# A change to a kernel

A Trainium2 kernel in raw Bass for eight cores. Each change is traced through the code before it is run; then its result is given, and at the end why.

## The inputs

From the reference program:

~~~python
kernel_name = 'mk_seq_preln_d1_jaxref_1024_a85ac7'
def setup_inputs(seed: int = 0):
    np.random.seed(seed)
    _w = jnp.asarray
    def _L0_attn_setup():
        import jax, jax.numpy as jnp
        import numpy as np
        N_HEAD = 16
        key = jax.random.key(seed)
        ks = jax.random.split(key, 5)
        B, T, C = (4, 1024, 1024)
        d = C // N_HEAD
        x = jax.random.normal(ks[0], (B, T, C), dtype=jnp.float32)
        w_attn = jax.random.normal(ks[1], (C, 3 * C), dtype=jnp.float32) * 0.02
        w_proj = jax.random.normal(ks[2], (C, C), dtype=jnp.float32) * 0.02
        embk = 0.02 * jax.random.normal(ks[3], (T, d), dtype=jnp.float32)
        embv = 0.02 * jax.random.normal(ks[4], (T, d), dtype=jnp.float32)
        return {'x': x, 'w_attn': w_attn, 'w_proj': w_proj, 'embk': embk, 'embv': embv}
    _L0_attn_in = _L0_attn_setup()
    def _L0_ffn_setup():
        import jax, jax.numpy as jnp
        import numpy as np
        B, S, D, H, E = (4, 2048, 1024, 2048, 8)
        key = jax.random.key(seed)
        ks = jax.random.split(key, 8)
        scale = 0.02
        return {'x': jax.random.normal(ks[0], (B, S, D), dtype=jnp.float32), 'Wr': jax.random.normal(ks[1], (D, E), dtype=jnp.float32) * scale, 'br': jnp.zeros((E,), dtype=jnp.float32), 'W1': jax.random.normal(ks[2], (E, D, H), dtype=jnp.float32) * scale, 'b1': jnp.zeros((E, H), dtype=jnp.float32), 'W2': jax.random.normal(ks[3], (E, H, D), dtype=jnp.float32) * scale, 'b2': jnp.zeros((E, D), dtype=jnp.float32)}
    _L0_ffn_in = _L0_ffn_setup()
    _d = {
        "L0_attn_x": _L0_attn_in["x"],
        "L0_attn_w_attn": _L0_attn_in["w_attn"],
        "L0_attn_w_proj": _L0_attn_in["w_proj"],
        "L0_attn_embk": _L0_attn_in["embk"],
        "L0_attn_embv": _L0_attn_in["embv"],
        "L0_ffn_Wr": _L0_ffn_in["Wr"],
        "L0_ffn_br": _L0_ffn_in["br"],
        "L0_ffn_W1": _L0_ffn_in["W1"],
        "L0_ffn_b1": _L0_ffn_in["b1"],
        "L0_ffn_W2": _L0_ffn_in["W2"],
        "L0_ffn_b2": _L0_ffn_in["b2"],
    }
    _x0 = _d["L0_attn_x"]
    _d["L0_attn_x"] = jax.random.normal(jax.random.fold_in(jax.random.key(seed), 1), (8, 2048, 1024), dtype=_x0.dtype)
    del _x0
    return _d
~~~

## The kernel

This version passes the check below. Parts that the changes do not touch are left out, as marked.

~~~python
import numpy as np
import ml_dtypes
import concourse.bass as bass
import concourse.mybir as mybir
from concourse.bass_utils import run_bass_kernel_spmd
from concourse.bass import AP
from contextlib import ExitStack
F32 = mybir.dt.float32
U32 = mybir.dt.uint32
I32 = mybir.dt.int32
BF16 = mybir.dt.bfloat16
AF = mybir.ActivationFunctionType
ALU = mybir.AluOpType
AXX = mybir.AxisListType.X
T = 2048
C = 1024
NT = 16
HD = 2048
NE = 8
NEGBIG = -1.0e30
NV = 256
NU = 128
ND = 1024
NK = 1152
WR = 1280
PAD = 384
NSLOT = 8
R_AHEAD = 10
Y_LAG = 8
NB = 15
NA = 8
XW = 1040
OUT = 1 << 20
NCONST = 13 * 16
NCROW = 8 + 7 + 64 + NB
WP = 4
class Ring:
    def __init__(self, size):
        self.at = {}
        self.uses = [0] * size
        self.n = 0
    def take(self, key):
        k = self.n % len(self.uses)
        self.n += 1
        self.at[key] = (k, self.uses[k])
        self.uses[k] += 1
def first_key(i):
    return max(0, (i - 8) * 128)
def chunks(n):
    return [(c, min(c + 512, n)) for c in range(0, n, 512)]
def projection_order():
    order = [("xtr", t, 0) for t in range(4)]
    for g in range(4):
        groups = [("q", g, p) for p in range(8)] + [("k", g, p) for p in range(8)] + [("v", g, s) for s in range(8)]
        for n, group in enumerate(groups):
            order.append(group)
            if g < 3 and n in (3, 8, 13, 18):
                order.append(("xtr", 4 * g + 4 + (n - 3) // 5, 0))
    return order
def distances(i):
    return min(i + 1, 8) * 128
def attention_order():
    order = [("r", v, c) for v in range(R_AHEAD) for c in range(len(chunks(distances(v // 16))))]
    order += [("rw", u, 0) for u in range(R_AHEAD // 2)] + [("rd", 0, 0), ("rd", 1, 0)]
    pending = None
    for n in range(NV + Y_LAG + 20):
        keys = range(len(chunks((n // 16 + 1) * 128)) if n < NV else 0)
        ahead = range(len(chunks(distances((n + R_AHEAD) // 16))) if n + R_AHEAD < NV else 0)
        groups = range((n - 2) // 128 + 1 if 0 <= n - 2 < NV else 0)
        for c in range(4):
            if c in keys:
                order.append(("qk", n, c))
            if c in ahead:
                order.append(("r", n + R_AHEAD, c))
            if c == 0 and 0 <= n - 1 < NV:
                order.append(("exp", n - 1, 0))
            if c in groups:
                order.append(("t", (n - 2, c), 0))
                if pending:
                    order.append(("av", pending, 0))
                pending = (n - 2, c)
        if n == NV + 2:
            order.append(("av", pending, 0))
        w = n - Y_LAG
        if 0 <= w < NV:
            order.append(("yrel", w, 0))
            if w % 8 == 7:
                order.append(("ys", w // 16, w % 16 // 8))
        if n % 2 == 1:
            if n + R_AHEAD < NV:
                order.append(("rw", (n + R_AHEAD) // 2, 0))
        else:
            m = n // 2
            if m + 2 < NU:
                order.append(("rd", m + 2, 0))
            if 0 <= m - 1 < NU:
                order.append(("pw", m - 1, 0))
            if 0 <= m - 2 < NU:
                order.append(("bt", m - 2, 0))
        i, e = divmod(n - Y_LAG - 15, 16)
        if 0 <= i < NT:
            if e == 0:
                order.append(("xl", i, 0))
            elif e == 2:
                order += [("yt", i, 0), ("proj", i, 0)]
            elif e == 4:
                order += [("nsc", i, 0), ("norm", i, 0), ("xst", i, 0)]
            elif e == 6:
                order.append(("xt", i, 0))
            elif e == 8:
                order.append(("lg", i, 0))
    return order
def build():
    nc = bass.Bass("TRN2", target_bir_lowering=False)
    x_in = nc.dram_tensor("x", [T, C], F32, kind="ExternalInput").ap()
    w_attn = nc.dram_tensor("w_attn", [C, 3 * C], F32, kind="ExternalInput").ap()
    w_proj = nc.dram_tensor("w_proj", [C, C], F32, kind="ExternalInput").ap()
    ekr_in = nc.dram_tensor("ekr", [64, ND], F32, kind="ExternalInput").ap()
    evr_in = nc.dram_tensor("evr", [ND, 64], F32, kind="ExternalInput").ap()
    wr_in = nc.dram_tensor("wr", [128, 64], F32, kind="ExternalInput").ap()
    br_in = nc.dram_tensor("br", [1, NE], F32, kind="ExternalInput").ap()
    w1_in = nc.dram_tensor("w1", [NE * 128, 8 * HD], F32, kind="ExternalInput").ap()
    b1_in = nc.dram_tensor("b1", [NE * 128, 16], F32, kind="ExternalInput").ap()
    w2_in = nc.dram_tensor("w2", [NE * 128, 16 * C], F32, kind="ExternalInput").ap()
    b2_in = nc.dram_tensor("b2", [NE, C], F32, kind="ExternalInput").ap()
    eye_bf = nc.dram_tensor("eye_bf", [128, 128], BF16, kind="ExternalInput").ap()
    crow_in = nc.dram_tensor("crow", [1, NCROW], F32, kind="ExternalInput").ap()
    pcol_in = nc.dram_tensor("pcol", [128, 2], F32, kind="ExternalInput").ap()
    tokid_in = nc.dram_tensor("tokid", [128, NT], I32, kind="ExternalInput").ap()
    upper_in = nc.dram_tensor("upper", [128, 128], BF16, kind="ExternalInput").ap()
    y_out = nc.dram_tensor("y", [T, C], F32, kind="ExternalOutput").ap()
    xs_w = nc.dram_tensor("xs", [NB * 256, XW // 2], I32, kind="Internal").ap()
    xs = xs_w.bitcast(BF16)
    btab = nc.dram_tensor("btab", [40, C], BF16, kind="Internal").ap()
    x_spill = nc.dram_tensor("x_spill", [T, C], F32, kind="Internal").ap()
    rs = nc.dram_tensor("rs", [NSLOT * 2 * 128, WR], BF16, kind="Internal").ap()
    bm = nc.dram_tensor("bm", [NSLOT * 2 * 128, WR], BF16, kind="Internal").ap()
# ... lines 138 to 162 left out
    with ExitStack() as gctx:
        E = gctx.enter_context
        def sem(name):
            return E(nc.semaphore(name))
        eye_sb = E(nc.sbuf_tensor("eye_sb", [128, 128], BF16))
        upper_sb = E(nc.sbuf_tensor("upper_sb", [128, 128], BF16))
        onesm_sb = E(nc.sbuf_tensor("onesm_sb", [128, 128], BF16))
        crow_sb = E(nc.sbuf_tensor("crow_sb", [128, NCROW], F32))
        pcol_sb = E(nc.sbuf_tensor("pcol_sb", [128, 2], F32))
        tokid_sb = E(nc.sbuf_tensor("tokid_sb", [128, NT], I32))
        br_sb = E(nc.sbuf_tensor("br_sb", [128, NE], F32))
        wr_sb = E(nc.sbuf_tensor("wr_sb", [128, 64], BF16))
        ekr_sb = E(nc.sbuf_tensor("ekr_sb", [128, ND], BF16))
        evf_sb = E(nc.sbuf_tensor("evf_sb", [128, 64], F32))
        st_sb = E(nc.sbuf_tensor("st_sb", [128, 64], F32))
        cst_sb = E(nc.sbuf_tensor("cst_sb", [128, 8], F32))
        mx_sb = E(nc.sbuf_tensor("mx_sb", [128, 2 * 16], F32))
        sum_sb = E(nc.sbuf_tensor("sum_sb", [128, 2 * 16], F32))
        ysc_sb = E(nc.sbuf_tensor("ysc_sb", [128, 2 * 16], F32))
        lg_sb = E(nc.sbuf_tensor("lg_sb", [128, 128], F32))
        xt_sb = E(nc.sbuf_tensor("xt_sb", [128, 2 * C], F32))
# ... lines 184 to 200 left out
        s_tab = sem("s_tab")
        s_exp = sem("s_exp")
        s_pw = [sem(f"s_pw{k}") for k in range(4)]
        s_bt = [sem(f"s_bt{k}") for k in range(3)]
        s_av = sem("s_av")
        s_yr = sem("s_yr")
        s_ysd = sem("s_ysd")
        s_ys = sem("s_ys")
        s_wp = sem("s_wp")
        s_xq = [sem(f"s_xq{k}") for k in range(2)]
        s_spill = [sem(f"s_spill{k}") for k in range(2)]
        s_xn2 = sem("s_xn2")
        s_btab = sem("s_btab")
        s_bst = sem("s_bst")
        s_bld = sem("s_bld")
        s_rt = sem("s_rt")
        s_rexp = sem("s_rexp")
        s_rank = sem("s_rank")
        s_scat = sem("s_scat")
        s_wf = [sem(f"s_wf{k}") for k in range(2)]
        s_w1 = [sem(f"s_w1{k}") for k in range(2)]
        s_w2 = [sem(f"s_w2{k}") for k in range(2)]
        s_b1 = [sem(f"s_b1{k}") for k in range(2)]
        s_xb = [sem(f"s_xb{k}") for k in range(3)]
        s_meta = [sem(f"s_meta{k}") for k in range(4)]
        s_xg = [sem(f"s_xg{k}") for k in range(3)]
        s_h = sem("s_h")
        s_relu = sem("s_relu")
        s_o = sem("s_o")
        s_ev = sem("s_ev")
        s_y = [sem(f"s_y{k}") for k in range(3)]
        with ExitStack() as actx:
            A = actx.enter_context
            q_sb = A(nc.sbuf_tensor("q_sb", [128, NT * XW], BF16))
            pt_sb = A(nc.sbuf_tensor("pt_sb", [128, 3 * 1024], BF16))
            neg_sb = A(nc.sbuf_tensor("neg_sb", [128, 128], BF16))
            evr_sb = A(nc.sbuf_tensor("evr_sb", [128, 8 * 64], BF16))
            gap_sb = A(nc.sbuf_tensor("gap_sb", [128, 128], BF16))
            k_sb = A(nc.sbuf_tensor("k_sb", [128, 8 * T], BF16))
            v_sb = A(nc.sbuf_tensor("v_sb", [128, 16 * C], BF16))
            with ExitStack() as p1:
                B = p1.enter_context
                xnT = B(nc.sbuf_tensor("xnT", [128, 2 * 8 * 512], BF16))
                wqkv_sb = B(nc.sbuf_tensor("wqkv_sb", [128, 8 * 3072], BF16))
                xn_sb = B(nc.sbuf_tensor("xn_sb", [128, 2 * C], BF16))
                zero_sb = B(nc.sbuf_tensor("zero_sb", [128, WR // 2], BF16))
                fill_sb = B(nc.sbuf_tensor("fill_sb", [128, XW], BF16))
                btab_sb = B(nc.sbuf_tensor("btab_sb", [40, C], BF16))
                bt32_sb = B(nc.sbuf_tensor("bt32_sb", [40, C], F32))
            rel_sb = A(nc.sbuf_tensor("rel_sb", [128, 6 * (PAD + NK)], BF16))
            prv_sb = A(nc.sbuf_tensor("prv_sb", [128, 4 * ND], BF16))
            p_sb = A(nc.sbuf_tensor("p_sb", [128, 2 * 2 * T], BF16))
            bt_sb = A(nc.sbuf_tensor("bt_sb", [128, 6 * ND], BF16))
            s_sb = A(nc.sbuf_tensor("s_sb", [128, 2 * T], F32))
            wproj_sb = A(nc.sbuf_tensor("wproj_sb", [128, 8 * C], BF16))
            y_sb = A(nc.sbuf_tensor("y_sb", [128, C], BF16))
            yT_sb = A(nc.sbuf_tensor("yT_sb", [128, C], BF16))
            ps_s = [A(nc.psum_tensor(f"ps_s{k}", [128, 512], F32)) for k in range(4)]
            ps_t = [A(nc.psum_tensor(f"ps_t{k}", [128, 1024], BF16)) for k in range(2)]
            ps_y = [A(nc.psum_tensor(f"ps_y{k}", [128, 512], F32)) for k in range(2)]
        with ExitStack() as fctx:
            A = fctx.enter_context
            hT_sb = A(nc.sbuf_tensor("hT_sb", [128, 2 * 4096], BF16))
            xg_sb = A(nc.sbuf_tensor("xg_sb", [128, 3 * 2 * C], F32))
            w_sb = A(nc.sbuf_tensor("w_sb", [128, 2 * 32768], BF16))
            ohx_sb = A(nc.sbuf_tensor("ohx_sb", [40, NB * 128], BF16))
            bias_sb = A(nc.sbuf_tensor("bias_sb", [40, C], BF16))
            b1_sb = A(nc.sbuf_tensor("b1_sb", [128, 2 * 16], F32))
            xb_sb = A(nc.sbuf_tensor("xb_sb", [128, 3 * 2 * C], BF16))
            meta_sb = A(nc.sbuf_tensor("meta_sb", [128, 4 * 4], I32))
            d_sb = A(nc.sbuf_tensor("d_sb", [128, 128], F32))
            pr_sb = A(nc.sbuf_tensor("pr_sb", [128, 128], F32))
            oh_sb = A(nc.sbuf_tensor("oh_sb", [128, 128], BF16))
            r16_sb = A(nc.sbuf_tensor("r16_sb", [128, 5 * 16], F32))
            r8_sb = A(nc.sbuf_tensor("r8_sb", [128, 4 * 8], F32))
            cmp_sb = A(nc.sbuf_tensor("cmp_sb", [128, 8 * 23], F32))
            eb_sb = A(nc.sbuf_tensor("eb_sb", [128, 3 * NB], F32))
            pos_sb = A(nc.sbuf_tensor("pos_sb", [128, NT], U32))
            widx_sb = A(nc.sbuf_tensor("widx_sb", [128, NB], U32))
        steps = [(n % 2) * NA + n // 2 for n in range(NB)]
        last_group = max(grp_no, key=grp_no.get)
        N_MS = 10
        N_NEG = NSLOT * 2 * 16
        q_f = q_sb[:].bitcast(F32).tensor
        q_i = q_sb[:].bitcast(I32).tensor
        def xt(i):
            return xt_sb[:, (i % 2) * C:(i % 2 + 1) * C]
        def xn(i):
            return xn_sb[:, (i % 2) * C:(i % 2 + 1) * C]
        ekr32 = v_sb[:, 0:2 * ND].bitcast(F32)
        evr32 = v_sb[:, 2 * ND:2 * ND + 1024].bitcast(F32)
        def xn2(i):
            return q_sb[:, i * XW:i * XW + C]
        def qT(v):
            i, h = divmod(v, 16)
            return q_sb[64 * (h % 2):64 * (h % 2) + 64, i * XW + h // 2 * 128:i * XW + (h // 2 + 1) * 128]
        def kT(v, a, b):
            h = v % 16
            return k_sb[64 * (h % 2):64 * (h % 2) + 64, h // 2 * T + a:h // 2 * T + b]
        def rel(v, a, b):
            o = v % 6 * (PAD + NK) + PAD
            return rel_sb[:, o + a:o + b]
        def prv(v, a, b):
            o = v % 4 * ND
            return prv_sb[:, o + a:o + b]
        def pw(v, a, b):
            o = v % 4 * T
            return p_sb[:, o + a:o + b]
        def bt(v):
            o = v % 6 * ND
            return bt_sb[:, o:o + ND]
        def sums(v):
            o = v // 16 % 2 * 16 + v % 16
            return sum_sb[:, o:o + 1]
        def neg_max(v, n):
            o = v % 4 * 8 + n
            return mx_sb[:, o:o + 1]
        def key_chunks(v):
            return chunks((v // 16 + 1) * 128)
        def count(u, ring, by=16):
            return by * (u // ring + 1)
        def w1(q, k0, k1):
            return w_sb[:, q * 32768 + k0 * HD:q * 32768 + k1 * HD]
        def w2(q, m0, m1):
            return w_sb[:, q * 32768 + 16384 + m0 * C:q * 32768 + 16384 + m1 * C]
        def xb(n):
            return xb_sb[:, (n % 3) * 2 * C:(n % 3 + 1) * 2 * C]
        def hT(n, m):
            return hT_sb[:, (n % 2) * 4096 + m * 256:(n % 2) * 4096 + (m + 1) * 256]
        def xg(n, half):
            o = (n % 3 * 2 + half) * C
            return xg_sb[:, o:o + C]
        def meta_gate(n, half):
            o = (n % 4 * 2 + half) * 2
            return meta_sb[:, o:o + 1].bitcast(F32)
        def meta_token(n, half):
            o = (n % 4 * 2 + half) * 2
            return meta_sb[:, o + 1:o + 2].bitcast(U32)
        def per_tile(t):
            return t.rearrange("p (i e) -> p i e", e=8)
        def spread_e(t16):
            return AP(t16.tensor, t16.offset, [t16.ap[0], [1, NT], [0, 8]])
        def spread_i(t8):
            return AP(t8.tensor, t8.offset, [t8.ap[0], [0, NT], [1, 8]])
        iota8 = crow_sb[:, 0:8]
        thr7 = crow_sb[:, 8:15]
        low88 = crow_sb[:, 15:79]
        bidx = crow_sb[:, 79:79 + NB]
        mx16, sum16, gate16, v16, pos16 = [r16_sb[:, k * 16:(k + 1) * 16] for k in range(5)]
        nb8, end8, s8, n8 = [r8_sb[:, k * 8:(k + 1) * 8] for k in range(4)]
        eb, same, wf = [eb_sb[:, k * NB:(k + 1) * NB] for k in range(3)]
        ps_rank = ps_y[1]
        ps_o = [ps_t[0][:].bitcast(F32), ps_t[1][:].bitcast(F32), ps_y[0][:], ps_y[1][:]]
        def bank_done(eng, key):
            k, use = bank_of[key]
            eng.wait_ge(s_free[k], use + 1)
        def bank_ready(eng, key):
            k, use = bank_of[key]
            eng.wait_ge(s_full[k], use + 1)
            return k
        def tbank_ready(eng, key):
            k, use = tbanks.at[key]
            eng.wait_ge(s_tfull[k], use + 1)
            return k
        def first_stage_over(eng):
            bank_ready(eng, ("v", 3, 7))
            eng.wait_ge(s_neg, 2 * N_NEG)
            eng.wait_ge(s_zero, N_NEG)
            eng.wait_ge(s_xsz, 16 * 2 * NB)
            eng.wait_ge(s_bst, 16)
        def sync_prog(sp):
# ... lines 372 to 382 left out
            sp.wait_ge(s_fill, 2)
            for b in range(2 * NB):
                sp.dma_start(out=xs_w[b * 128:(b + 1) * 128, :], in_=fill_sb[:].bitcast(I32)).then_inc(s_xsz, 16)
            for kind, u, b in stage2:
                i = u // 8 if kind in ("rw", "rd", "pw", "bt") else u
                if kind in ("rw", "rd", "pw", "bt"):
                    lo, n = first_key(i), (i + 1) * 128
                    nn, nd = n - lo, distances(i)
                    slot = (u % NSLOT) * 2 * 128 * WR
                    dram_skew = [[WR - 1, 128], [128 * WR, 2], [1, nn]]
                if kind == "rw":
                    for v in (2 * u, 2 * u + 1):
                        for c in range(len(chunks(nd))):
                            bank_done(sp, ("r", v, c))
                    if u >= NSLOT:
                        sp.wait_ge(s_rd[(u - NSLOT) % 3], count(u - NSLOT, 3))
                    sp.dma_start(out=AP(rs.tensor, slot + 128 + ND - nd, [[WR, 128], [128 * WR, 2], [1, nd]]),
                                 in_=AP(prv_sb[:].tensor, (u % 2) * 2 * ND, [[4 * ND, 128], [ND, 2], [1, nd]])
                                 ).then_inc(s_rw[u % 4], 16)
                elif kind == "rd":
                    sp.wait_ge(s_rw[u % 4], count(u, 4))
                    if u == 0:
                        sp.wait_ge(s_neg, 2 * N_NEG)
# ... lines 406 to 411 left out
                elif kind == "pw":
                    sp.wait_ge(s_exp, 2 * u + 2)
                    if u == 0:
                        sp.wait_ge(s_zero, N_NEG)
                    if u >= NSLOT:
                        sp.wait_ge(s_bt[(u - NSLOT) % 3], count(u - NSLOT, 3, 32))
                    sp.dma_start(out=AP(bm.tensor, slot + WR - 1 - nn, dram_skew),
                                 in_=AP(p_sb[:].tensor, (u % 2) * 2 * T + lo, [[4 * T, 128], [T, 2], [1, nn]])
                                 ).then_inc(s_pw[u % 4], 16)
                elif kind == "bt":
                    sp.wait_ge(s_pw[u % 4], count(u, 4))
                    if u >= 3:
                        sp.wait_ge(s_yr, 2 * u - 4)
                    for hh in range(2):
                        row = ((u % NSLOT) * 2 + hh) * 128
# ... lines 427 to 441 left out
            sp.wait_ge(s_scat, 16 * NT)
            for n, b in enumerate(steps):
                if n >= 4:
                    sp.wait_ge(s_y[(n - 4) % 3], 32 * ((n - 4) // 3 + 1))
# ... lines 446 to 455 left out
            for k in range(3):
                sp.wait_ge(s_y[k], 32 * ((NB - k + 2) // 3))
        def scalar_prog(act):
            act.wait_ge(s_ms, N_MS)
            def norm_scale(n):
                o = (n % 2) * 32
                act.wait_ge(s_st, 3 * (n + 1))
                act.activation(st_sb[:, o + 16:o + 17], st_sb[:, o + 14:o + 15], AF.Ln, bias=cst_sb[:, 0:1]).then_inc(s_rs, 1)
                act.wait_ge(s_rs, 2 * n + 1)
                act.activation(st_sb[:, o + 15:o + 16], st_sb[:, o + 16:o + 17], AF.Exp, bias=cst_sb[:, 2:3],
                               scale=cst_sb[:, 1:2]).then_inc(s_rs, 1)
# ... lines 467 to 487 left out
            for kind, u, b in stage2:
                if kind == "r":
                    if u == 0 and b == 0:
                        first_stage_over(act)
                    elif u >= 4 and u % 2 == 0 and b == 0:
                        act.wait_ge(s_rw[(u // 2 - 2) % 4], count(u // 2 - 2, 4))
                    a, e = chunks(distances(u // 16))[b]
                    k = bank_ready(act, ("r", u, b))
                    act.copy(prv(u, a, e), ps_s[k][:, 0:e - a]).then_inc(s_free[k], 1)
                elif kind == "exp":
                    i = u // 16
                    last = len(key_chunks(u)) - 1
                    if u >= 4:
                        act.wait_ge(s_pw[(u // 2 - 2) % 4], count(u // 2 - 2, 4))
                        tbank_ready(act, ("t", (u - 4, (u - 4) // 128)))
                    if u % 16 == 0 and i >= 2:
# ... lines 504 to 506 left out
                    act.activation(pw(u, 0, n), s_sb[:, u % 2 * T:u % 2 * T + n], AF.Exp, bias=neg_max(u, last),
                                   scale=-1.0, accum_out=sums(u)).then_inc(s_exp, 1)
                elif kind == "t" and grp_no[u] % 3 == 2:
                    copy_group(act, act.copy, u)
# ... lines 511 to 533 left out
        def copy_group(eng, copy, key):
            n = grp_no[key]
            v, g = key
            w = min(8, v // 16 + 1 - 8 * g) * 128
            k = tbank_ready(eng, ("t", key))
            if n >= 3:
                eng.wait_ge(s_av, n - 2)
            copy(pt_sb[:, (n % 3) * 1024:(n % 3) * 1024 + w], ps_t[k][:, 0:w]).then_inc(s_tfree[k], 1)
        def vector_prog(dve):
# ... lines 543 to 555 left out
            def norm_stats(n, src):
                o = (n % 2) * 32
                dve.bn_stats(st_sb[:, o:o + 6], src[:, 0:512]).then_inc(s_st, 1)
                dve.bn_stats(st_sb[:, o + 6:o + 12], src[:, 512:1024]).then_inc(s_st, 1)
                dve.wait_ge(s_st, 3 * n + 2)
                dve.bn_aggr(st_sb[:, o + 13:o + 15], st_sb[:, o:o + 12]).then_inc(s_st, 1)
            def norm_tile(t):
                o = (t % 2) * 32
                dve.wait_ge(s_x[t % 2], 16 * (t // 2 + 1))
                norm_stats(t, xt(t))
                dve.wait_ge(s_rs, 2 * t + 2)
                if t >= 2:
                    tbank_ready(dve, ("xtr", t - 2))
                dve.tensor_scalar(xn(t), xt(t), st_sb[:, o + 13:o + 14], st_sb[:, o + 15:o + 16],
                                  ALU.subtract, ALU.mult).then_inc(s_xn, 1)
            ev_last = AP(evf_sb[:].tensor, 0, [[64, 128], [0, 8], [1, 64]])
            norm_tile(0)
            for kind, g, p in stage1:
                if kind == "xtr" and g + 1 < NT:
                    norm_tile(g + 1)
                    if g == 3:
# ... lines 577 to 580 left out
                elif kind == "v":
                    k = bank_ready(dve, (kind, g, p))
                    o = (4 * g + p // 2) * C + (p % 2) * 512
                    if g == 0 and p == 0:
                        dve.wait_ge(s_tab, 2)
                    dve.tensor_tensor(v_sb[:, o:o + 512].rearrange("p (h d) -> p h d", d=64),
# ... lines 587 to 590 left out
            for kind, u, b in stage2:
                if kind == "qk":
# ... lines 593 to 595 left out
                    if b == 0:
                        dve.wait_ge(s_rd[u // 2 % 3], count(u // 2, 3))
                        if u >= 2:
                            dve.wait_ge(s_exp, u - 1)
                        else:
                            dve.wait_ge(s_tab, 3)
                    else:
                        bank_done(dve, ("qk", u, b - 1))
                    k = bank_ready(dve, ("qk", u, b))
                    if e <= lo:
                        zero = rel(u, -1, 0)
                        bias = AP(zero.tensor, zero.offset, [zero.ap[0], [0, e - a]])
                    else:
                        bias = rel(u, a - lo, e - lo)
                    dve.tensor_tensor_reduce(s_sb[:, u % 2 * T + a:u % 2 * T + e], ps_s[k][:, 0:e - a], bias, -1.0,
                                             3.0e38 if b == 0 else neg_max(u, b - 1), ALU.add, ALU.min,
                                             neg_max(u, b)).then_inc(s_free[k], 1)
                elif kind == "t" and grp_no[u] % 3 != 2:
                    copy_group(dve, dve.tensor_copy, u)
                elif kind == "ys":
                    i = u
                    tot = sum_sb[:, (i % 2) * 16 + 8 * b:(i % 2) * 16 + 8 * b + 8]
                    inv = ysc_sb[:, b * 16:b * 16 + 8]
                    dve.wait_ge(s_yr, 16 * i + 8 * b + 8)
                    if i >= 1:
                        tbank_ready(dve, ("yt", i - 1))
# ... lines 622 to 655 left out
            dve.wait_ge(s_rt, 5)
            dve.tensor_tensor(per_tile(oh_sb[:]), spread_i(iota8), spread_e(v16), ALU.is_equal).then_inc(s_rt, 1)
            dve.wait_ge(s_rexp, 1)
            dve.tensor_reduce(sum16, per_tile(pr_sb[:]), axis=AXX, op=ALU.add).then_inc(s_rt, 1)
# ... lines 660 to 688 left out
            dve.wait_ge(s_rt, 20)
            dve.tensor_reduce(pos16, per_tile(lg_sb[:]), axis=AXX, op=ALU.add).then_inc(s_rt, 1)
            dve.wait_ge(s_rt, 21)
            dve.tensor_copy(pos_sb[:], pos16).then_inc(s_rt, 1)
            ind = cmp_sb[:, 0:7 * NB].rearrange("p (b e) -> p b e", e=7)
            dve.tensor_tensor(ind, AP(end8.tensor, end8.offset, [end8.ap[0], [0, NB], [1, 7]]),
                              AP(bidx.tensor, bidx.offset, [bidx.ap[0], [1, NB], [0, 7]]), ALU.is_le).then_inc(s_rt, 1)
            dve.wait_ge(s_rt, 23)
            dve.tensor_reduce(eb, ind, axis=AXX, op=ALU.add).then_inc(s_rt, 1)
            dve.memset(same, 0.0).then_inc(s_rt, 1)
            dve.wait_ge(s_rt, 25)
            dve.tensor_tensor(same[:, 1:NA], eb[:, 1:NA], eb[:, 0:NA - 1], ALU.is_equal).then_inc(s_rt, 1)
            dve.tensor_tensor(same[:, NA + 1:NB], eb[:, NA + 1:NB], eb[:, NA:NB - 1], ALU.is_equal).then_inc(s_rt, 1)
            dve.wait_ge(s_rt, 27)
            dve.tensor_scalar(wf, same, float(OUT), pcol_sb[:, 0:1], ALU.mult, ALU.add).then_inc(s_rt, 1)
            dve.wait_ge(s_rt, 28)
            dve.scalar_tensor_tensor(widx_sb[:], eb, 128.0, wf, ALU.mult, ALU.add).then_inc(s_rt, 1)
            dve.tensor_scalar(ohx_sb[:].rearrange("p (b t) -> p b t", t=128),
                              AP(eb.tensor, eb.offset, [[3 * NB, 40], [1, NB], [0, 128]]),
                              pcol_sb[0:40, 1:2], None, ALU.is_equal).then_inc(s_rt, 1)
            for n in range(NB):
                dve.wait_ge(s_xg[n % 3], 32 * (n // 3 + 1))
                for half in range(2):
                    for dc in range(2):
                        dve.wait_ge(s_o, 4 * n + 2 * half + dc + 1)
# ... lines 714 to 716 left out
        def tensor_prog(pe):
            def bank_free(key):
                k, use = bank_of[key]
                if use > 0:
                    pe.wait_ge(s_free[k], use)
                return k
            def tbank_free(key):
                k, use = tbanks.at[key]
                if use > 0:
                    pe.wait_ge(s_tfree[k], use)
                return k
            def transposes(key, src, n):
                k = tbank_free(key)
                for cb in range(n):
                    ins = pe.transpose(ps_t[k][:, cb * 128:(cb + 1) * 128], src[:, cb * 128:(cb + 1) * 128], eye_sb[:])
                ins.then_inc(s_tfull[k], 1)
            pe.wait_ge(s_const, NCONST)
            for kind, g, p in stage1:
# ... lines 735 to 738 left out
                if p == 0:
                    pe.wait_ge(s_wq["qkv".index(kind)], 128)
                if kind == "q" and p == 0:
                    for t in range(4 * g, 4 * g + 4):
                        tk, use = tbanks.at[("xtr", t)]
                        pe.wait_ge(s_tfree[tk], use + 1)
                k = bank_free((kind, g, p))
                for kk in range(8):
                    xcol = (g % 2) * 4096 + kk * 512
                    if kind == "v":
                        ins = pe.matmul(ps_s[k][:], xnT[:, xcol + (p // 2) * 128:xcol + (p // 2 + 1) * 128],
                                        wqkv_sb[:, kk * 3072 + 2 * C + (p % 2) * 512:kk * 3072 + 2 * C + (p % 2 + 1) * 512],
                                        start=(kk == 0), stop=(kk == 7))
                    else:
                        wcol = kk * 3072 + (C if kind == "k" else 0) + p * 128
                        ins = pe.matmul(ps_s[k][:], wqkv_sb[:, wcol:wcol + 128], xnT[:, xcol:xcol + 512],
                                        start=(kk == 0), stop=(kk == 7))
# ... lines 756 to 760 left out
            for kind, u, b in stage2:
# ... lines 762 to 772 left out
                elif kind == "t":
                    v, g = u
                    pe.wait_ge(s_exp, v + 1)
                    transposes(("t", u), pw(v, g * 1024, (g + 1) * 1024), min(8, v // 16 + 1 - 8 * g))
                elif kind == "av":
# ... lines 778 to 780 left out
                    pe.wait_ge(s_tfree[tk], use + 1)
                    opens = h % 8 == 0 and g == 0
                    if opens and i >= 1:
                        pe.wait_ge(s_ys, 2 * (i - 1) + h // 8 + 1)
                    o = (grp_no[u] % 3) * 1024
                    for j in range(min(8, i + 1 - 8 * g)):
                        col = (8 * g + j) * C + h * 64
                        ins = pe.matmul(ps_y[h // 8][:, (h % 8) * 64:(h % 8 + 1) * 64], pt_sb[:, o + j * 128:o + (j + 1) * 128],
                                        v_sb[:, col:col + 64], start=(opens and j == 0), stop=False, skip_group_check=True)
                    ins.then_inc(s_av, 1)
                elif kind == "yrel":
                    i, h = divmod(u, 16)
                    nt = distances(i) // 128
                    pe.wait_ge(s_bt[u // 2 % 3], count(u // 2, 3, 32))
                    for j in range(nt):
                        ins = pe.matmul(ps_y[h // 8][:, (h % 8) * 64:(h % 8 + 1) * 64], bt(u)[:, j * 128:(j + 1) * 128],
                                        evr_sb[:, (8 - nt + j) * 64:(9 - nt + j) * 64], start=False,
                                        stop=(h % 8 == 7 and j == nt - 1), skip_group_check=True)
                    ins.then_inc(s_yr, 1)
                elif kind == "yt":
                    pe.wait_ge(s_ys, 2 * u + 2)
# ... lines 802 to 819 left out
                    pe.wait_ge(s_tfree[tk], use + 1)
                    k = bank_free(("lg", u))
                    for kk in range(8):
                        ins = pe.matmul(ps_s[k][:, 0:8], yT_sb[:, kk * 128:(kk + 1) * 128], wr_sb[:, kk * 8:(kk + 1) * 8],
                                        start=(kk == 0), stop=(kk == 7))
                    ins.then_inc(s_full[k], 1)
            pe.wait_ge(s_rt, 6)
            pe.matmul(ps_rank[:, 0:128], upper_sb[:], oh_sb[:], start=True, stop=False, skip_group_check=True)
            for d in range(1, 17):
                ins = pe.matmul(ps_rank[:, d * 8:136], onesm_sb[:], oh_sb[:, 0:(17 - d) * 8],
                                start=False, stop=(d == 16), skip_group_check=True)
            ins.then_inc(s_rank, 1)
            def onehot(n):
                b = steps[n]
                return ohx_sb[:, b * 128:(b + 1) * 128]
            def second(n):
                q = n % 2
                if n == 0:
                    pe.wait_ge(s_wf[1], 16 * WP)
                else:
                    pe.wait_ge(s_w2[q], 16 * WP * ((n + 1) // 2))
                pe.wait_ge(s_relu, 16 * n + 16)
                for half in range(2):
                    for dc in range(2):
                        if n >= 1:
                            pe.wait_ge(s_ev, 4 * (n - 1) + 2 * half + dc + 1)
                        for m in range(16):
                            pe.matmul(ps_o[2 * half + dc], hT(n, m)[:, half * 128:(half + 1) * 128],
                                      w2(q, m, m + 1)[:, dc * 512:(dc + 1) * 512], start=(m == 0), stop=False)
                        pe.matmul(ps_o[2 * half + dc], onehot(n), bias_sb[:, dc * 512:(dc + 1) * 512],
                                  start=False, stop=True).then_inc(s_o, 1)
            pe.wait_ge(s_rt, 30)
            pe.wait_ge(s_bld, 16)
            for k in range(2):
                pe.wait_ge(s_free[k], banks.uses[k])
                pe.wait_ge(s_free[2 + k], rbanks.uses[k])
            for n in range(NB):
                q = n % 2
                if n == 0:
                    pe.wait_ge(s_wf[0], 16 * WP)
                else:
                    pe.wait_ge(s_w1[q], 16 * WP * ((n + 1) // 2))
                pe.wait_ge(s_xb[n % 3], 32 * (n // 3 + 1))
                for m in range(16):
                    if m % 2 == 0 and 16 * n + m >= 8:
                        pe.wait_ge(s_relu, 16 * n + m - 6)
                    for kk in range(8):
                        ins = pe.matmul(ps_s[m // 2 % 4][:, m % 2 * 256:m % 2 * 256 + 256],
                                        w1(q, kk, kk + 1)[:, m * 128:(m + 1) * 128],
                                        xb(n)[:, kk * 256:(kk + 1) * 256], start=(kk == 0), stop=(kk == 7))
                    ins.then_inc(s_h, 1)
                if n >= 1:
                    second(n - 1)
            second(NB - 1)
        def gpsimd_prog(gp):
            gp.dma_start(out=eye_sb[:], in_=eye_bf).then_inc(s_const, 16)
            gp.dma_start(out=ekr32[0:64, :], in_=ekr_in).then_inc(s_const, 16)
            gp.dma_start(out=ekr32[64:128, :], in_=ekr_in).then_inc(s_const, 16)
            for j in range(3):
# ... lines 879 to 881 left out
                if j == 0:
# ... lines 883 to 888 left out
                    gp.dma_start(out=tokid_sb[:], in_=tokid_in).then_inc(s_const, 16)
                    gp.dma_start(out=br_sb[:], in_=AP(br_in.tensor, 0, [[0, 128], [1, NE]])).then_inc(s_const, 16)
                    gp.dma_start(out=wr_sb[:], in_=wr_in).then_inc(s_const, 16)
                    for r in (0, 32):
# ... lines 893 to 895 left out
            gp.wait_ge(s_const, NCONST)
            gp.tensor_copy(btab_sb[0:8, :], bt32_sb[0:8, :]).then_inc(s_btab, 1)
            gp.tensor_copy(btab_sb[32:40, :], bt32_sb[32:40, :]).then_inc(s_btab, 1)
            gp.wait_ge(s_btab, 3)
            gp.tensor_tensor(bt32_sb[32:40, :], bt32_sb[32:40, :], btab_sb[32:40, :], ALU.subtract).then_inc(s_btab, 1)
            gp.wait_ge(s_btab, 4)
            gp.tensor_copy(btab_sb[32:40, :], bt32_sb[32:40, :]).then_inc(s_btab, 1)
            gp.wait_ge(s_btab, 5)
            gp.dma_start(out=btab, in_=btab_sb[:]).then_inc(s_bst, 16)
            first_stage_over(gp)
            for k in range(8):
                gp.dma_start(out=wproj_sb[:, k * C:(k + 1) * C], in_=w_proj[k * 128:(k + 1) * 128, :]).then_inc(s_wp, 16)
            bank_ready(gp, ("qk", NV - 1, len(key_chunks(NV - 1)) - 1))
            for k in range(WP):
                gp.dma_start(out=w1(0, 8 // WP * k, 8 // WP * (k + 1)), in_=w1_in[0:128, 16384 // WP * k:16384 // WP * (k + 1)]
                             ).then_inc(s_wf[0], 16)
            gp.wait_ge(s_av, len(grp_no))
            for k in range(WP):
                gp.dma_start(out=w2(0, 16 // WP * k, 16 // WP * (k + 1)), in_=w2_in[0:128, 16384 // WP * k:16384 // WP * (k + 1)]
                             ).then_inc(s_wf[1], 16)
            reg_sorted = gp.to_reg(NB * 256 - 1)
            reg_expert = gp.to_reg(NE * 128 - 1)
            reg_token = gp.to_reg(T - 1)
            gp.wait_ge(s_xsz, 16 * 2 * NB)
            gp.wait_ge(s_rt, 22)
            for i in range(NT):
                gp.indirect_dma_start(xs_w, bass.IndirectOffsetOnAxis(pos_sb[:, i:i + 1], 0),
                                      q_sb[:, i * XW:(i + 1) * XW].bitcast(I32), None,
                                      bounds_check=reg_sorted, oob_is_err=False).then_inc(s_scat, 16)
            def weights1(n):
                b = steps[n]
                for k in range(WP):
                    gp.indirect_dma_start(w1(n % 2, 8 // WP * k, 8 // WP * (k + 1)), None, w1_in,
                                          bass.IndirectOffsetOnAxis(widx_sb[:, b:b + 1], 0), element_offset=16384 // WP * k,
                                          bounds_check=reg_expert, oob_is_err=False).then_inc(s_w1[n % 2], 16)
            def weights2(n):
                b = steps[n]
                for k in range(WP):
                    gp.indirect_dma_start(w2(n % 2, 16 // WP * k, 16 // WP * (k + 1)), None, w2_in,
                                          bass.IndirectOffsetOnAxis(widx_sb[:, b:b + 1], 0), element_offset=16384 // WP * k,
                                          bounds_check=reg_expert, oob_is_err=False).then_inc(s_w2[n % 2], 16)
            def biases1(n):
                b = steps[n]
                gp.indirect_dma_start(b1_sb[:, n % 2 * 16:n % 2 * 16 + 16], None, b1_in,
                                      bass.IndirectOffsetOnAxis(widx_sb[:, b:b + 1], 0),
                                      bounds_check=reg_expert, oob_is_err=False).then_inc(s_b1[n % 2], 16)
            def rows_out(n):
                for half in range(2):
                    gp.wait_ge(s_ev, 4 * n + 2 * half + 2)
                    gp.indirect_dma_start(y_out, bass.IndirectOffsetOnAxis(meta_token(n, half), 0), xg(n, half), None,
                                          bounds_check=reg_token, oob_is_err=False).then_inc(s_y[n % 3], 16)
            gp.wait_ge(s_rt, 29)
            biases1(0)
            biases1(1)
            weights1(1)
            weights2(1)
            gp.wait_ge(s_scat, 16 * NT)
            for k in range(2):
                gp.wait_ge(s_spill[k], 16 * NT // 2)
            for n in range(NB):
                gp.wait_ge(s_meta[n % 4], 32 * (n // 4 + 1))
                if n >= 3:
                    gp.wait_ge(s_y[n % 3], 32 * (n // 3))
                for half in range(2):
                    gp.indirect_dma_start(xg(n, half), None, x_spill, bass.IndirectOffsetOnAxis(meta_token(n, half), 0),
                                          bounds_check=reg_token, oob_is_err=False).then_inc(s_xg[n % 3], 16)
                if n + 2 < NB:
                    gp.wait_ge(s_h, 16 * (n + 1))
                    weights1(n + 2)
                    gp.wait_ge(s_relu, 16 * (n + 1))
                    biases1(n + 2)
                if n >= 1:
                    if n + 1 < NB:
                        gp.wait_ge(s_o, 4 * n)
                        weights2(n + 1)
                    rows_out(n - 1)
            rows_out(NB - 1)
        with nc.Block() as block:
            block.sync(sync_prog)
# ... lines 975 to 980 left out
def _host_consts():
    bf = ml_dtypes.bfloat16
    eye = np.eye(128, dtype=np.float32).astype(bf)
    crow = np.concatenate([np.arange(8) - 8, 256 * np.arange(1, 8), np.tril(np.ones((8, 8))).reshape(-1),
                           np.arange(NB)]).astype(np.float32)[None]
    pcol = np.stack([np.arange(128), np.full(128, -1)], axis=1).astype(np.float32)
    pcol[0:8, 1] = np.arange(8)
    pcol[32:40, 1] = np.arange(8)
    tokid = (np.arange(NT)[None] * 128 + np.arange(128)[:, None]).astype(np.int32)
    upper = np.triu(np.ones((128, 128), dtype=np.float32), 1).astype(bf)
    return dict(eye_bf=eye, crow=crow, pcol=pcol, tokid=tokid, upper=upper)
def by_partition(w, n):
    w = np.asarray(w, dtype=np.float32)
    return np.ascontiguousarray(w.reshape(w.shape[0], n, 128, w.shape[2]).transpose(0, 2, 1, 3).reshape(w.shape[0] * 128, -1))
_BUILD_CACHE = {}
def _get_nc():
    if "nc" not in _BUILD_CACHE:
        _BUILD_CACHE["nc"] = build()
    return _BUILD_CACHE["nc"]
def kernel(L0_attn_x, L0_attn_w_attn, L0_attn_w_proj, L0_attn_embk, L0_attn_embv,
# ... lines 1001 to 1006 left out
    wr = by_partition(np.asarray(L0_ffn_Wr)[None], C // 128)
    br = np.ascontiguousarray(np.asarray(L0_ffn_br, dtype=np.float32).reshape(1, NE))
    w1 = by_partition(L0_ffn_W1, C // 128)
    b1 = by_partition(np.asarray(L0_ffn_b1)[:, :, None], HD // 128)
    w2 = by_partition(L0_ffn_W2, HD // 128)
    b2 = np.ascontiguousarray(np.asarray(L0_ffn_b2, dtype=np.float32))
    far_first = ND - 1 - np.arange(ND)
# ... lines 1014 to 1016 left out
    common = dict(w_attn=w_attn, w_proj=w_proj, ekr=ekr, evr=evr,
                  wr=wr, br=br, w1=w1, b1=b1, w2=w2, b2=b2,
                  **_host_consts())
    in_maps = [dict(common, x=np.ascontiguousarray(x[b])) for b in range(8)]
# ... lines 1021 to 1023 left out
~~~

## The check

Each version is built for the chip and then run in the instruction-level simulator with its race detector on. The run must end, and the outputs must be finite and agree with the reference within bounds. A version can fail by a data race, a semaphore race, a deadlock, NaN or inf, wrong values, a read of memory that it has not written, or a refusal by the build. The simulator fills memory that was never written with NaN and refuses most reads of bytes that still belong to an earlier tile. The race detector takes semaphore waits and drains, with what follows from them, as order. Queue order serves between TensorE's matmuls and transposes, except in the row-tile case below; on another engine it does not order a compute instruction's write after an earlier compute instruction's read, whatever the distance. It also counts as data races, when nothing orders them, two engines on one PSUM bank and 32-partition quadrant, reads included; two matmuls from different row tiles of one tiling mode into one bank and quadrant; and two Pool instructions in which different Q7 cores both read or both write the same 16 partitions, the cores being counted from each operand's start partition. A wait on an engine's compute instruction covers its earlier compute instructions. Most reads of SBUF or PSUM bytes last written under another tensor's name are refused, padding included.

## Change 1, to the kernel above

~~~diff
--- before.py
+++ after.py
@@ -25,7 +25,7 @@
 WR = 1280
 PAD = 384
 NSLOT = 8
-R_AHEAD = 10
+R_AHEAD = 9
 Y_LAG = 8
 NB = 15
 NA = 8
@@ -34,6 +34,7 @@
 NCONST = 13 * 16
 NCROW = 8 + 7 + 64 + NB
 WP = 4
+FP = 16
 class Ring:
     def __init__(self, size):
         self.at = {}
@@ -86,13 +87,12 @@
             order.append(("yrel", w, 0))
             if w % 8 == 7:
                 order.append(("ys", w // 16, w % 16 // 8))
-        if n % 2 == 1:
-            if n + R_AHEAD < NV:
-                order.append(("rw", (n + R_AHEAD) // 2, 0))
-        else:
+        if n % 2 == 0:
             m = n // 2
             if m + 2 < NU:
                 order.append(("rd", m + 2, 0))
+            if n + R_AHEAD < NV:
+                order.append(("rw", (n + R_AHEAD) // 2, 0))
             if 0 <= m - 1 < NU:
                 order.append(("pw", m - 1, 0))
             if 0 <= m - 2 < NU:
@@ -217,7 +217,7 @@
         s_rexp = sem("s_rexp")
         s_rank = sem("s_rank")
         s_scat = sem("s_scat")
-        s_wf = [sem(f"s_wf{k}") for k in range(2)]
+        s_wf = [sem(f"s_wf{k}") for k in range(4)]
         s_w1 = [sem(f"s_w1{k}") for k in range(2)]
         s_w2 = [sem(f"s_w2{k}") for k in range(2)]
         s_b1 = [sem(f"s_b1{k}") for k in range(2)]
@@ -249,9 +249,9 @@
                 bt32_sb = B(nc.sbuf_tensor("bt32_sb", [40, C], F32))
             rel_sb = A(nc.sbuf_tensor("rel_sb", [128, 6 * (PAD + NK)], BF16))
             prv_sb = A(nc.sbuf_tensor("prv_sb", [128, 4 * ND], BF16))
+            s_sb = A(nc.sbuf_tensor("s_sb", [128, 2 * T], F32))
             p_sb = A(nc.sbuf_tensor("p_sb", [128, 2 * 2 * T], BF16))
             bt_sb = A(nc.sbuf_tensor("bt_sb", [128, 6 * ND], BF16))
-            s_sb = A(nc.sbuf_tensor("s_sb", [128, 2 * T], F32))
             wproj_sb = A(nc.sbuf_tensor("wproj_sb", [128, 8 * C], BF16))
             y_sb = A(nc.sbuf_tensor("y_sb", [128, C], BF16))
             yT_sb = A(nc.sbuf_tensor("yT_sb", [128, C], BF16))
@@ -277,7 +277,7 @@
             eb_sb = A(nc.sbuf_tensor("eb_sb", [128, 3 * NB], F32))
             pos_sb = A(nc.sbuf_tensor("pos_sb", [128, NT], U32))
             widx_sb = A(nc.sbuf_tensor("widx_sb", [128, NB], U32))
-        steps = [(n % 2) * NA + n // 2 for n in range(NB)]
+        steps = [n // 2 if n % 2 == 0 else NB - 1 - n // 2 for n in range(NB)]
         last_group = max(grp_no, key=grp_no.get)
         N_MS = 10
         N_NEG = NSLOT * 2 * 16
@@ -698,7 +698,7 @@
             dve.memset(same, 0.0).then_inc(s_rt, 1)
             dve.wait_ge(s_rt, 25)
             dve.tensor_tensor(same[:, 1:NA], eb[:, 1:NA], eb[:, 0:NA - 1], ALU.is_equal).then_inc(s_rt, 1)
-            dve.tensor_tensor(same[:, NA + 1:NB], eb[:, NA + 1:NB], eb[:, NA:NB - 1], ALU.is_equal).then_inc(s_rt, 1)
+            dve.tensor_tensor(same[:, NA:NB - 1], eb[:, NA:NB - 1], eb[:, NA + 1:NB], ALU.is_equal).then_inc(s_rt, 1)
             dve.wait_ge(s_rt, 27)
             dve.tensor_scalar(wf, same, float(OUT), pcol_sb[:, 0:1], ALU.mult, ALU.add).then_inc(s_rt, 1)
             dve.wait_ge(s_rt, 28)
@@ -829,15 +829,18 @@
                 ins = pe.matmul(ps_rank[:, d * 8:136], onesm_sb[:], oh_sb[:, 0:(17 - d) * 8],
                                 start=False, stop=(d == 16), skip_group_check=True)
             ins.then_inc(s_rank, 1)
+            def first_loaded(j):
+                for k in range(4):
+                    pe.wait_ge(s_wf[k], FP * 4 * (j + 1))
             def onehot(n):
                 b = steps[n]
                 return ohx_sb[:, b * 128:(b + 1) * 128]
             def second(n):
                 q = n % 2
-                if n == 0:
-                    pe.wait_ge(s_wf[1], 16 * WP)
+                if n < 2:
+                    first_loaded(2 * n + 1)
                 else:
-                    pe.wait_ge(s_w2[q], 16 * WP * ((n + 1) // 2))
+                    pe.wait_ge(s_w2[q], 16 * WP * (n // 2))
                 pe.wait_ge(s_relu, 16 * n + 16)
                 for half in range(2):
                     for dc in range(2):
@@ -855,10 +858,10 @@
                 pe.wait_ge(s_free[2 + k], rbanks.uses[k])
             for n in range(NB):
                 q = n % 2
-                if n == 0:
-                    pe.wait_ge(s_wf[0], 16 * WP)
+                if n < 2:
+                    first_loaded(2 * n)
                 else:
-                    pe.wait_ge(s_w1[q], 16 * WP * ((n + 1) // 2))
+                    pe.wait_ge(s_w1[q], 16 * WP * (n // 2))
                 pe.wait_ge(s_xb[n % 3], 32 * (n // 3 + 1))
                 for m in range(16):
                     if m % 2 == 0 and 16 * n + m >= 8:
@@ -905,14 +908,25 @@
             first_stage_over(gp)
             for k in range(8):
                 gp.dma_start(out=wproj_sb[:, k * C:(k + 1) * C], in_=w_proj[k * 128:(k + 1) * 128, :]).then_inc(s_wp, 16)
+            def first_weights(j, e):
+                w_in, cols = (w1_in, w1(j // 2, 0, 8)) if j % 2 == 0 else (w2_in, w2(j // 2, 0, 16))
+                for k in range(FP):
+                    if j > 0 or k >= 4:
+                        gp.wait_ge(s_wf[k % 4], FP * 4 * j + 16 * (k // 4))
+                    if j == 3 and k == FP - 8:
+                        for m in range(4):
+                            gp.wait_ge(s_pw[m], count(NU - 4 + m, 4))
+                    if j == 3 and k == FP - 4:
+                        gp.wait_ge(s_yr, NV)
+                    w = 16384 // FP
+                    gp.dma_start(out=cols[:, k * w:(k + 1) * w], in_=w_in[e * 128:(e + 1) * 128, k * w:(k + 1) * w]
+                                 ).then_inc(s_wf[k % 4], 16)
             bank_ready(gp, ("qk", NV - 1, len(key_chunks(NV - 1)) - 1))
-            for k in range(WP):
-                gp.dma_start(out=w1(0, 8 // WP * k, 8 // WP * (k + 1)), in_=w1_in[0:128, 16384 // WP * k:16384 // WP * (k + 1)]
-                             ).then_inc(s_wf[0], 16)
+            first_weights(0, 0)
             gp.wait_ge(s_av, len(grp_no))
-            for k in range(WP):
-                gp.dma_start(out=w2(0, 16 // WP * k, 16 // WP * (k + 1)), in_=w2_in[0:128, 16384 // WP * k:16384 // WP * (k + 1)]
-                             ).then_inc(s_wf[1], 16)
+            first_weights(1, 0)
+            gp.wait_ge(s_exp, NV)
+            first_weights(2, NE - 1)
             reg_sorted = gp.to_reg(NB * 256 - 1)
             reg_expert = gp.to_reg(NE * 128 - 1)
             reg_token = gp.to_reg(T - 1)
@@ -947,8 +961,7 @@
             gp.wait_ge(s_rt, 29)
             biases1(0)
             biases1(1)
-            weights1(1)
-            weights2(1)
+            first_weights(3, NE - 1)
             gp.wait_ge(s_scat, 16 * NT)
             for k in range(2):
                 gp.wait_ge(s_spill[k], 16 * NT // 2)
~~~

### Trace

1. The hunks, in order.
- `R_AHEAD` 10 to 9: how early "r" and "rw" items are issued.
- `FP = 16`: pieces per first weight load.
- `attention_order`: "rw" moves to even `n`, after "rd".
- `s_wf`: 2 semaphores become 4.
- `s_sb` is allocated before `p_sb` and `bt_sb`: new addresses for all three.
- `steps`: odd steps now count down from block 14.
- `same`: the upper half compares with the next block.
- PE: `first_loaded`, and new counts on `s_w1` and `s_w2`.
- Pool: `first_weights(0..3)` replace two loads and `weights1(1)`, `weights2(1)`.

2. Does the new order issue every "rw" once, after its "r"? The prologue gives r 0..8 and rw 0..3. At n=0, `(n + R_AHEAD) // 2` is 4, needing r 8 (prologue) and r 9 (issued at n=0). At n=2, u=5 needs r 11, issued at n=2. The last is n=246: u=127, r 255. So 4..127 follow without a gap. rd m+2 at step m needs rw m+2, issued at step m-2; for m=0, rw 2 is in the prologue. This closes.

3. Can sync now block in rw m+4 while ACT needs something behind it? rw m+4 waits for the last chunk of r 2m+9. On ACT that chunk may follow exp 2m-1, which waits for `s_pw` of pair m-3 (sync step m-2) and for qk, which needs rd m-1 (step m-3). yrel 2m-9, earlier on PE, needs bt m-5 (step m-3). r 2m+9 has an odd index and makes no `s_rw` wait; the even r 2m+8 waits for rw m+2, step m-2. Everything needed lies in earlier steps, so there is no cycle.

4. Can `s_rw[u % 4]` or `s_rd` be met by the wrong increments? rw u+4 is issued at step u; sync waited for rw u at rd u, step u-2. ACT's wait for rw p-2 comes before its r copies of pair p, and rw p+2 waits for copies of pair p+2, later on ACT. For `s_rd`, qk of pair m-4 waits for its own rd; the lines protecting the rel slot before rd m-1 are left out, and their place relative to "rw" is not changed in kind. `if u >= NSLOT` still protects the DRAM slot. No fault here.

5. Where do buffers lie now? Bytes from the start of `actx`: q 0, pt 33280, neg 39424, evr 39680, gap 40704, k 40960, v 73728, rel 106496, prv 124928, s 133120, p 149504, bt 165888 to 178176, wproj onward unchanged. In `fctx`: hT 16384 bytes, xg 24576, so w_sb starts at 40960. w1(0) is exactly k, w2(0) exactly v. w1(1) is 106496..139264: rel, prv and the first 6144 bytes of s. w2(1) is 139264..172032: the rest of s, all of p, and 6144 bytes of bt. The total is unchanged.

6. Do the moved buffers race with phase one? s and p lie inside wqkv (122880..172032); bt also covers xn, zero and part of fill. DVE's first s write waits for `s_rd`, hence rw 0, hence ACT's r copies, which follow `first_stage_over(act)`. That includes the last v projection, `s_zero` and `s_xsz`. bt loads follow pw and exp, later still. Ordered.

7. ohx is written by DVE after `s_rt` 28 and b1 by Pool after `s_rt` 29; both follow all logits, the last of which PE issues after yrel 255. The bias load is in left-out sync lines; its gate cannot be read. Its former overlay was s, freed at exp 255, so an early gate would be a hazard; this remains a small risk.

8. First loads: are the old bytes dead? j=0 follows the last qk matmul, so k is dead. j=1 follows `s_av` complete, so v is dead. j=2 follows `gp.wait_ge(s_exp, NV)`. exp 255 consumes s, after DVE's qk, which read rel and waited for `s_rd`; sync waited for each `s_rw` before its rd, so prv reads are over. Each link ends before exp 255, apart from ACT's left-out wait on qk, which exp's data requires.

9. j=3: pieces are 2048 bytes. Pieces 0..4 cover s, 5..12 cover p, 13..15 cover bt. The `s_pw` gate stands only at k=8, while pieces 5..7 already overwrite p. Is that a race? `first_weights(3, NE - 1)` stands after `gp.wait_ge(s_rt, 29)`. That value follows all logits, thus yrel 255 and every `s_bt` wait, and sync waited `s_pw` before each bt. The p reads by transposes also end before `s_av`, already waited. The suspicion closes; the inner gates are redundant.

10. `s_wf` counts. Each j puts four DMAs of 16 on each semaphore, 64 = `FP * 4`. Before piece k Pool waits for `64j + 16(k // 4)`, so no two DMAs on one semaphore are in flight. The Trainium skill's DMA page warns against sharing in flight; this avoids it. PE waits 64 and 192 for first layers 0 and 1, 128 and 256 for second layers: all match j=0,2,1,3. The f32 to bf16 cast is issued from Pool, as that page requires.

11. Later counts. `weights1(2)` and `weights1(3)` are now each the first on `s_w1[0]` and `s_w1[1]`: 64, matching `16 * WP * (n // 2)`. n=14: seventh load on slot 0, 448. The same holds for `s_w2`. weights1(3) follows `s_h` 32 and weights2(3) follows `s_o` 8, so PE has finished with, and earlier waited for, the first loads.

12. Blocks and experts. `steps` is 0,14,1,13,...,8,7: each of 15 once. Slot 1 runs 14 down to 8, and `same[:, NA:NB - 1]` compares b with b+1, its predecessor. same[14] stays 0, so biases1(1) loads. Is block 14 always expert 7? `eb` counts ends at or below 14 among seven. With expert 7 nonempty, experts 0..6 end by block 14, since the total is at most 15. With it empty, seven experts use at most (2048 + 7·255)/256, so 14 blocks. eb[14] is 7 always. Block 0 still takes expert 0, as before. `onehot` and sync use the same `steps`. Skipped loads keep slot contents of the same expert, biases too.

13. Weighing: counts, orders and overlays close on printed lines. The riskiest access is the j=3 overwrite of p and bt, closed by `gp.wait_ge(s_rt, 29)`; j=2 is closed by `gp.wait_ge(s_exp, NV)`. The one residue is the unseen bias gate over bt. The forecast is a pass.

Verdict before the run: it passes the check (chance of passing: 83 in 100).

### Result

The version passed the check. It also gave the right result on a Trainium2 chip.

## Why change 1 passed

A near version failed with a semaphore race:

~~~text
SemaphoreRace: Pool (I-24073) waits for semaphore $159 s_wf0 >= 16, which can be met by Pool (I-24069) (incremented it to 16) and also by Pool (I-24072) (incremented it to 64): on hardware the wait may pass after either.
~~~

From that version to this one:

~~~diff
--- before.py
+++ after.py
@@ -830,4 +830,7 @@
                                 start=False, stop=(d == 16), skip_group_check=True)
             ins.then_inc(s_rank, 1)
+            def first_loaded(j):
+                for k in range(4):
+                    pe.wait_ge(s_wf[k], FP * 4 * (j + 1))
             def onehot(n):
                 b = steps[n]
@@ -836,5 +839,5 @@
                 q = n % 2
                 if n < 2:
-                    pe.wait_ge(s_wf[2 * n + 1], 16 * FP)
+                    first_loaded(2 * n + 1)
                 else:
                     pe.wait_ge(s_w2[q], 16 * WP * (n // 2))
@@ -857,5 +860,5 @@
                 q = n % 2
                 if n < 2:
-                    pe.wait_ge(s_wf[2 * n], 16 * FP)
+                    first_loaded(2 * n)
                 else:
                     pe.wait_ge(s_w1[q], 16 * WP * (n // 2))
@@ -909,6 +912,6 @@
                 w_in, cols = (w1_in, w1(j // 2, 0, 8)) if j % 2 == 0 else (w2_in, w2(j // 2, 0, 16))
                 for k in range(FP):
-                    if k >= 4:
-                        gp.wait_ge(s_wf[j], 16 * (k - 3))
+                    if j > 0 or k >= 4:
+                        gp.wait_ge(s_wf[k % 4], FP * 4 * j + 16 * (k // 4))
                     if j == 3 and k == FP - 8:
                         for m in range(4):
@@ -918,5 +921,5 @@
                     w = 16384 // FP
                     gp.dma_start(out=cols[:, k * w:(k + 1) * w], in_=w_in[e * 128:(e + 1) * 128, k * w:(k + 1) * w]
-                                 ).then_inc(s_wf[j], 16)
+                                 ).then_inc(s_wf[k % 4], 16)
             bank_ready(gp, ("qk", NV - 1, len(key_chunks(NV - 1)) - 1))
             first_weights(0, 0)
~~~

The easiest place to break is the Pool's pacing of the sixteen pieces per weight half. Every DMA adds 16 through independent engine completions, so an intermediate count reached while several DMAs with no order between them are in flight on one semaphore names none of them. The DMA page warns of this, and the detector states it in its message.

In the near version the pieces of one `j` all used `s_wf[j]`. At k = 4 the line `gp.wait_ge(s_wf[j], 16 * (k - 3))` asked for 16 with four DMAs outstanding. The message fits: I-24069 brought `s_wf0` to 16, I-24072 to 64, and I-24073 waited for 16. Only the wait for piece 4 of j = 0 asks for 16 on `s_wf0`, so these are pieces 0 and 3 and that wait.

Here `.then_inc(s_wf[k % 4], 16)` gives the four outstanding pieces separate semaphores. `gp.wait_ge(s_wf[k % 4], FP * 4 * j + 16 * (k // 4))` makes each piece wait for all earlier ones on its semaphore, across `j` too: 64 at j = 1, k = 0. `first_loaded` then waits for 64, 192, 128 and 256, matching j = 0, 2, 1, 3 on each of the four.

In the near version PE still waited for `16 * FP`, the full 256, and an early Pool wait only widened the issue window. Harm on a chip from it is unlikely, and not run.

The trace in hindsight. The forecast was right. Step 10 decided it: it recounted 64 per semaphore and `j`, and found that "no two DMAs on one semaphore are in flight". Offsets, block order and PE counts recount as written: w2(1) at 139264..172032 covers 6144 bytes of `bt_sb`, and slot 0 reaches 448 at n = 14.

The residue in step 7, the unprinted gate of the bias load over `bt_sb`, is settled by the pass under the detector. Steps 4, 7, 8 and 9 lean on left-out lines: the rel slot's guard, the bias gate, ACT's wait on qk, and how `s_rt` follows the logits. Step 12's "Block 0 still takes expert 0" holds whether or not expert 0 receives a token.

To carry over. When a large load is split into pieces with several DMAs outstanding, check that each increment an intermediate wait does not count is ordered after that wait or after the increments it counts, and that the final consumer waits for the full count on every semaphore used.
